# A change to a kernel

A Trainium2 kernel in raw Bass. Each change is traced through the code before it is run; then its result is given, and at the end why.

## The inputs

The reference program's inputs, by name, type and shape:

~~~text
L0_attn_x: float16 [4, 512, 512]
L0_attn_Wq: float16 [512, 512]
L0_attn_Wk: float16 [512, 128]
L0_attn_Wv: float16 [512, 128]
L0_attn_Wo: float16 [512, 512]
L0_ffn_SU_ug: float32 [512]
L0_ffn_SU_dp: float32 [2048]
L0_ffn_Wscale_ug: float32 [4096]
L0_ffn_Wscale_dp: float32 [512]
L0_ffn_W_up: float32 [2048, 512]
L0_ffn_W_gate: float32 [2048, 512]
L0_ffn_W_down: float32 [512, 2048]
L1_attn_Wq: float32 [384, 512]
L1_attn_Wk: float32 [384, 512]
L1_attn_Wv: float32 [384, 512]
L1_attn_Wo: float32 [512, 384]
L1_attn_Wb: float32 [6, 512]
L1_attn_Wa: float32 [6, 512]
L1_attn_Wg: float32 [384, 512]
L1_attn_conv_q: float32 [384, 4]
L1_attn_conv_k: float32 [384, 4]
L1_attn_conv_v: float32 [384, 4]
L1_attn_o_norm_w: float32 [64]
L1_attn_A_log: float32 [6]
L1_attn_dt_bias: float32 [6]
L1_ffn_up_weight: float32 [2048, 512]
L1_ffn_down_weight: float32 [512, 2048]
L1_ffn_up_scale: float32 [2048]
L1_ffn_down_scale: float32 [512]
L1_ffn_output_scale: float32 [1]
~~~

## The kernel

This version passes the check below. Parts that the changes do not touch are left out, as marked.

~~~python
import concourse.bass as bass
from concourse import mybir
from contextlib import ExitStack
F32 = mybir.dt.float32
F16 = mybir.dt.float16
I32 = mybir.dt.int32
ALU = mybir.AluOpType
ACT = mybir.ActivationFunctionType
AX = mybir.AxisListType
P = 128
B, T, D = 4, 512, 512
KT = D // P
TT = T // P
NT = B * TT
NH, NKV = 32, 8
G = NH // NKV
DH = D // NH
VW = 2 * DH
SC = G * TT
INTER = 2048
FT = INTER // P
UG = 2 * FT
NCH = UG // 4
RAISE = 16.0
NU = B * NKV
STEPS = SC // 2
BSTEPS = NKV * STEPS
LAG = 9
SLOTS = 4
OT = KT + 1
FFN_STEP = 32
DOWN_END = (8, 16, 24, 32)
# ... lines 33 to 43 stand in the diff
        b, m = t // BSTEPS, t % BSTEPS
        if t % STEPS == 0 and 0 < t <= NU * STEPS:
            order.append(("mT", t // STEPS - 1))
        if t % 16 == Q_STEP and t // 16 + 1 < NU // 2:
            order.append(("q", t // 16 + 1))
        if m == V_STEP and b + 1 < B:
            order.append(("v", b + 1))
        if m == K_STEP and b + 1 < B:
            order.append(("k", b + 1))
        if b and m in OUT_STEP:
            order.append(("wo", (b - 1) * TT + OUT_STEP.index(m)))
    return {k: n for n, k in enumerate(order)}
def layer0(nc, d, x1_dram):
    ctx = ExitStack()
    with ctx:
        def sb(name, shape, dt):
            return ctx.enter_context(nc.sbuf_tensor(name, shape, dt))
        def sem(name):
            return ctx.enter_context(nc.semaphore(name))
        bank = [ctx.enter_context(nc.psum_tensor(f"bank{i}", [P, 512], F32)) for i in range(8)]
        SA, SB, OB, GB, MISC = bank[0:2], bank[2:4], bank[4], bank[5:7], bank[7]
        ident = sb("ident", [P, P], F16)
# ... lines 66 to 71 stand in the diff
        wo = sb("wo", [P, KT, D], F16)
        ug_hi = sb("ug_hi", [P, KT, 2 * INTER], F16)
        ug_lo = sb("ug_lo", [P, KT, 2 * INTER], F16)
        dn = sb("dn", [P, FT, D], F32)
        su_raw = sb("su_raw", [P, KT], F32)
        sud = sb("sud", [P, FT], F32)
        sudn = sb("sudn", [P, FT], F32)
        wsc = sb("wsc", [P, UG], F32)
        wsd = sb("wsd", [P, D], F32)
        amax = sb("amax", [P, 1 + NCH], F32)
        amaxa = sb("amaxa", [P, 1 + NCH], F32)
        powr = sb("powr", [P, 1 + NCH], F32)
        invp = sb("invp", [P, 1 + NCH], F32)
        sun = sb("sun", [P, KT], F32)
        suc = sb("suc", [P, 2, KT], F32)
        usc = sb("usc", [P, UG], F32)
        gsc = sb("gsc", [P, FT], F32)
        hsc = sb("hsc", [P, FT], F32)
        xnT = sb("xnT", [P, KT, B * T], F16)
        st = sb("st", [P, NT, 6], F32)
        mv = sb("mv", [P, NT, 2], F32)
        sd = sb("sd", [P, NT], F32)
# ... lines 94 to 102 stand in the diff
        kst = sb("kst", [P, T], F16)
        qB = sb("qB", [P, 2, T], F16)
        mS = sb("mS", [P, 2, TT, P], F16)
        probs = sb("probs", [P, 2 * G, T], F16)
# ... lines 107 to 109 left out
        otok = sb("otok", [P, SC, 32], F16)
        oT = sb("oT", [P, OT, T], F16)
        tg = sb("tg", [P, T], F32)
        fd = sb("fd", [P, 2, D], F32)
# ... lines 114 to 157 stand in the diff
                sp.wait_ge(S["mb_took"], MB["k", b] + 1)
                if u < SLOTS:
                    sp.wait_ge(S["slots_set"], 2)
                else:
                    sp.wait_ge(S["sb_ps"], (u - SLOTS + 1) * SC)
                for j in range(G):
                    r = 64 * (u % 2) + DH * j
                    sp.dma_start(qs[32 * j:32 * j + DH, slot, :], qst[r:r + DH, u // 2 % 2, :]).then_inc(S[f"heads_in{slot}"], 16)
# ... lines 166 to 173 stand in the diff
                    tt = OUT_STEP.index(m)
                    n = b * TT + tt
                    if n >= 2:
# ... lines 177 to 181 left out
                    sp.wait_ge(S["x1_ready"], n + 1)
                    sp.dma_start(x1_dram[b, tt], x1[:, tt % 2, :]).then_inc(S[f"x1_out{tt % 2}"], 16)
            sp.wait_ge(S["x1_out0"], 16 * NT // 2)
# ... lines 185 to 213 stand in the diff
                v.tensor_scalar(amaxa[:, c:c + 1], amaxa[:, c:c + 1], 1e-30, None, ALU.max).then_inc(S["pow_a"], 1)
                v.wait_ge(S["pow_a"], 3 * c + 1)
                v.tensor_scalar(powr[:, c:c + 1].bitcast(I32), amaxa[:, c:c + 1].bitcast(I32), 0x7F800000, None,
                                ALU.bitwise_and).then_inc(S["pow_a"], 1)
                v.wait_ge(S["pow_a"], 3 * c + 2)
                v.reciprocal(invp[:, c:c + 1], powr[:, c:c + 1]).then_inc(S["pow_a"], 1)
                v.wait_ge(S["pow_a"], 3 * c + 3)
            v.tensor_reduce(amax[:, 0:1], su_raw[:, :], AX.X, ALU.max,
                            apply_absolute_value=True).then_inc(S["amax_ready"], 1)
            power_of_two(0)
# ... lines 224 to 286 stand in the diff
                qt, j = divmod(i, G)
                v.tensor_reduce(mS[:, u % 2, qt, 32 * j + DH:32 * j + DH + 1], SA[n % 2][:, :], AX.X,
                                ALU.max).then_inc(S["max_done"], 1)
            def q_aug(u):
                v.wait_ge(S["mb_full"], MB["mT", u] + 1)
                v.wait_ge(S[f"heads_in{u % SLOTS}"], 128 * (u // SLOTS + 1))
                if u >= 2:
                    v.wait_ge(S["sb_ps"], (u - 1) * SC)
                v.tensor_tensor(qB[:, u % 2, :], qs[:, u % SLOTS, :], MISC[:, :].bitcast(F16)[:, 0:T],
# ... lines 296 to 305 stand in the diff
                                       ALU.mult, ALU.mult).then_inc(S["gb_took"], 1)
            def to_tokens(u):
                v.wait_ge(S["pv_done"], (u + 1) * TT)
# ... lines 309 to 311 left out
            def divide(u):
                g = u % NKV
                v.wait_ge(S["o_free"], u + 1)
                v.reciprocal(rl[:, :].rearrange("p (c d) -> p c d", d=1), oblk[:, :, DH:DH + 1]).then_inc(S["rl_ready"], 1)
# ... lines 316 to 321 left out
            def to_features(u):
                pair = u // 2
                v.wait_ge(S["o_done"], u + 1)
                if pair >= OT:
# ... lines 326 to 333 stand in the diff
            def second_gate(n):
                v.wait_ge(S["th_ready"], n + 1)
                v.scalar_tensor_tensor(th[:, n % 2, :], th[:, n % 2, :], 1.0, fd[:, n % 2, :],
                                       ALU.add, ALU.mult).then_inc(S["g2_done"], 1)
            def gated(n):
                v.wait_ge(S["g2_done"], n + 1)
                v.wait_ge(S["mb_full"], MB["wo", n] + 1)
                v.scalar_tensor_tensor(fd[:, n % 2, :], MISC[:, :], 0.5, th[:, n % 2, :],
                                       ALU.mult, ALU.mult).then_inc(S["mb_took"], 1)
            def residual(n):
                v.wait_ge(S["mb_took"], MB["wo", n] + 1)
# ... lines 345 to 357 stand in the diff
                    up_mul((t - 2) // BSTEPS, ((t - 2) % BSTEPS - FFN_STEP) // 2)
                if t % STEPS == 0 and 0 < t <= NU * STEPS:
                    q_aug(t // STEPS - 1)
                if t % STEPS == 2 and 0 <= t // STEPS - 2 < NU:
# ... lines 362 to 370 left out
                if b and m - 1 in OUT_STEP:
                    gated((b - 1) * TT + OUT_STEP.index(m - 1))
                if b and m - 2 in OUT_STEP:
# ... lines 374 to 405 stand in the diff
                    for slot in range(SLOTS):
                        a.wait_ge(S[f"heads_in{slot}"], 128 * (b * NKV // SLOTS))
                a.activation(kst[:, :], MISC[:, :], ACT.Copy).then_inc(S["mb_took"], 1)
            def evict_q(i):
                a.wait_ge(S["mb_full"], MB["q", i] + 1)
# ... lines 411 to 413 left out
                a.activation(qst[:, i % 2, :], MISC[:, :], ACT.Copy).then_inc(S["mb_took"], 1)
            def evict_v(b):
                a.wait_ge(S["mb_full"], MB["v", b] + 1)
                if b >= 2:
                    a.wait_ge(S["pv_done"], (b - 1) * NKV * TT)
                a.activation(vaug[:, b % 2, :, :, 0:DH], MISC[:, :].rearrange("p (t g c) -> p t g c", t=TT, g=NKV),
                             ACT.Copy).then_inc(S["mb_took"], 1)
            def exps(n):
                a.wait_ge(S["sb_ps"], n + 1)
                if n >= 2 * G:
                    a.wait_ge(S["pv_done"], n // G - 1)
# ... lines 425 to 449 stand in the diff
                if t % 16 == Q_STEP + 1 and t // 16 + 1 < NU // 2:
                    evict_q(t // 16 + 1)
                if m == V_STEP + 1 and b + 1 < B:
                    evict_v(b + 1)
                if m == K_STEP + 1 and b + 1 < B:
                    evict_k(b + 1)
                if b and m - 1 in DOWN_END:
# ... lines 457 to 491 stand in the diff
                pe.wait_ge(S["mb_took"], MB["q", i])
                b, tile = divmod(i, KT)
                for kt in range(KT):
                    mm = pe.matmul(MISC[:, :], wq[:, kt, tile * P:(tile + 1) * P], xnb(b, kt), start=kt == 0, stop=kt == KT - 1)
                mm.then_inc(S["mb_full"], 1)
            def project_k(b):
                if b:
                    pe.wait_ge(S["mb_took"], MB["k", b])
# ... lines 500 to 502 left out
            def project_v(b):
                pe.wait_ge(S["mb_took"], MB["v", b])
                for tt in range(TT):
                    for kt in range(KT):
                        mm = pe.matmul(MISC[:, tt * P:(tt + 1) * P], xnT[:, kt, b * T + tt * P:b * T + (tt + 1) * P],
                                       wv[:, kt, :], start=kt == 0, stop=kt == KT - 1)
                mm.then_inc(S["mb_full"], 1)
            def project_o(n):
# ... lines 511 to 516 stand in the diff
                mm.then_inc(S["mb_full"], 1)
            def turn_maxima(u):
                pe.wait_ge(S["mb_took"], MB["mT", u])
                pe.wait_ge(S["max_done"], (u + 1) * SC)
                bk = MISC[:, :].bitcast(F16)
                for qt in range(TT):
                    mm = pe.transpose(bk[:, qt * P:(qt + 1) * P], mS[:, u % 2, qt, :], ident[:, :])
                mm.then_inc(S["mb_full"], 1)
            def score_a(n):
                u, i = divmod(n, SC)
                qt, j = divmod(i, G)
                pe.matmul(SA[n % 2][:, :], qs[32 * j:32 * j + 32, u % SLOTS, qt * P:(qt + 1) * P],
                          ks[32 * j:32 * j + 32, u % SLOTS, :], start=True, stop=True).then_inc(S["sa_ps"], 1)
# ... lines 530 to 534 left out
            def four_scores(t):
# ... lines 536 to 539 left out
                if second and (t - LAG) % STEPS == 0:
                    pe.wait_ge(S["mb_took"], MB["mT", (t - LAG) // STEPS] + 1)
# ... lines 542 to 551 left out
            def weigh(w):
# ... lines 553 to 557 left out
                if kt == 0 and g == 0:
                    pe.wait_ge(S["mb_took"], MB["v", b] + 1)
                for j in range(G):
                    mm = pe.matmul(OB[32 * j:32 * j + 32, :], vaug[:, b % 2, kt, g, :], probs[:, (G * w + j) % (2 * G), :],
# ... lines 562 to 571 stand in the diff
                mm = pe.matmul(GB[n % 2][:, :], w[:, kt, col:col + P], xnb(b, kt), start=r == 0, stop=r == 2 * KT - 1)
# ... lines 573 to 602 stand in the diff
                    project_v(b + 1)
                if m == K_STEP and b + 1 < B:
                    project_k(b + 1)
# ... lines 606 to 617 left out
LEVELS = (4, 5, 6)
SYS = LH * NB
ORDER = (3, 4, 5, 0, 1, 2, 6, 7, 8)
# ... lines 621 to 625 left out
HT = 2048 // P
# ... lines 627 to 632 left out
        for tt in range(TT):
# ... lines 634 to 637 left out
        for tt in range(TT + 1):
# ... lines 639 to 655 left out
def layer1(nc, d, x1_dram, lt_dram, s_dram, t_dram, out_dram):
    VI, AI = bank_order()
    ctx = ExitStack()
    with ctx:
        def sb(name, shape, dt=F32):
            return ctx.enter_context(nc.sbuf_tensor(name, shape, dt))
        def sem(name):
            return ctx.enter_context(nc.semaphore(name))
# ... lines 664 to 668 left out
        ident, upto, after, ones = (cmat[:, i, :] for i in range(4))
# ... lines 670 to 676 left out
        up = sb("up", [P, KT, 2048], F16)
        down = sb("down", [P, HT, D], F16)
# ... lines 679 to 694 left out
        st = sb("l1_st", [P, TT, 6])
        mv = sb("l1_mv", [P, TT, 2])
        rs0 = sb("rs0", [P, TT])
        rs = sb("l1_rs", [P, TT])
# ... lines 699 to 716 left out
        def quadrants(i):
            half = big[:, i].rearrange("p h c -> p (h c)")
# ... lines 719 to 729 left out
        fd, th, sqf, ba = ca, ct, yT[:, 0, :], yT[0:2 * LH, 1, :]
# ... lines 731 to 757 left out
        S = {n: sem("l1_" + n) for n in sum(OWN.values(), []) + [
            "const", "w_in0", "w_in1", "wo_in", "up_in0", "up_in1", "dn_in0", "dn_in1",
            "turns", "m_h", "m_r", "m_a", "m_p", "un_r", "w1h_r", "w1l_r", "up_r", "down_r",
            "pads", "usn_r", "dsc_r", "negA_r", "onw_r"]}
# ... lines 762 to 772 left out
        def _(sp):
            def load_x(n):
                sp.dma_start(xb, x1_dram[n].rearrange("t p n -> p t n")).then_inc(S["xb_in"], 16)
            load_x(0)
            for i in range(2):
                sp.dma_start(wst[:, 2 * i:2 * i + 2], d["w1"][:, 2 * i:2 * i + 2]).then_inc(S[f"w_in{i}"], 16)
# ... lines 779 to 786 left out
            sp.dma_start(dnst[0], d["downw"][:, 0:HT // 2]).then_inc(S["dn_in0"], 16)
            sp.wait_ge(S["up_r"], 1)
            sp.dma_start(dnst[1], d["downw"][:, HT // 2:]).then_inc(S["dn_in1"], 16)
            sp.dma_start(wo1[:, :, :], d["wo1"]).then_inc(S["wo_in"], 16)
            for b in range(B):
# ... lines 792 to 810 left out
                for par in range(2):
                    sp.dma_start(ssol[par * SYS:(par + 1) * SYS],
                                 s_dram.rearrange("(s q h) (b i) -> q (h b) s i", s=2, q=2, i=BS)[par]).then_inc(S["s_in"], 16)
# ... lines 814 to 837 left out
            sp.wait_ge(S["out0"], 16 * B * TT // 2)
            sp.wait_ge(S["out1"], 16 * B * TT // 2)
        @block.gpsimd
        def _(pool):
# ... lines 842 to 844 left out
            def rsqrt_var(n):
                pool.wait_ge(S["rs0_r"], n + 1)
                pool.tensor_tensor(rs[:, :], rs0[:, :], expo[:, 0:TT], ALU.pow).then_inc(S["rs_r"], 1)
# ... lines 848 to 858 left out
            def hidden(b, ht):
# ... lines 860 to 863 left out
                pool.tensor_tensor(hid[:, 1, ht, :], r32s[ht % 2][:, :], hid[:, 0, ht, :], ALU.subtract).then_inc(S["hid_r"], 1)
# ... lines 865 to 926 left out
        def _(v):
# ... lines 928 to 981 left out
            for b in range(B):
# ... lines 983 to 987 left out
                def conv(m):
                    n = b * NM + m
                    v.wait_ge(S["a_took"], AI[b, "pre", m] + 1)
                    src, c, cm = pre[:, m % 2, :], cas[m % 3], ORDER[m]
# ... lines 992 to 1164 left out
                    v.scalar_tensor_tensor(fd[:, :], take("wo", tt)[:, :], 0.5, th[:, :], ALU.mult, ALU.mult).then_inc(S["v_took"], 1)
# ... lines 1166 to 1169 left out
        def _(a):
            def turn_x(n, kts):
                for kt in kts:
                    a.wait_ge(S["a_full"], AI[n, "xT", kt] + 1)
                    a.activation(xT[:, kt, :, :].rearrange("p a b -> p (a b)"), abank[AI[n, "xT", kt] % 3][:, :].bitcast(F16), ACT.Copy).then_inc(S["a_took"], 1)
# ... lines 1175 to 1298 left out
        def _(pe):
            pe.wait_ge(S["const"], 16 * 12)
            def turn_x(n, kts):
                for kt in kts:
                    past(pe, "a_took", AI[n, "xT", kt] - 2)
                    pe.wait_ge(S["xl_r"], (n + 1) * TT)
                    bk = abank[AI[n, "xT", kt] % 3][:, :].bitcast(F16)
                    for i, t in enumerate((xh, xl)):
                        for tt in range(TT):
                            mm = pe.transpose(bk[:, i * T + tt * P:i * T + (tt + 1) * P], t[:, tt, kt * P:(kt + 1) * P], ident16[:, :])
                    mm.then_inc(S["a_full"], 1)
            turn_x(0, range(KT))
            for b in range(B):
# ... lines 1312 to 1395 left out
                for tt in range(TT):
# ... lines 1397 to 1410 left out
                    if tt == 1:
                        bk = afill("sT")
                        pe.wait_ge(S["small_r"], b * 5 + 3)
                        pe.transpose(bk[0:TT * LH, 0:P], sn.rearrange("p t h -> p (t h)"), ident).then_inc(S["a_full"], 1)
# ... lines 1415 to 1427 left out
                for tt in range(TT + 1):
# ... lines 1429 to 1433 left out
                    def product_X(lv):
# ... lines 1435 to 1437 left out
                        else:
                            pe.wait_ge(S["v_took"], VI[b, "Y", tt, lv - 1] + 1)
# ... lines 1440 to 1449 left out
                    def products_Y(lv):
                        fill, full, E, qs = ((vfill, "v_full", E4, 2), (afill, "a_full", E5, 1))[lv - LEVELS[0]]
# ... lines 1452 to 1454 left out
                        else:
                            pe.wait_ge(S["v_took"], VI[b, "YT", tt, lv - 1] + 1)
                        pe.wait_ge(S["v_took"], VI[b, "X", tt, lv] + 1)
# ... lines 1458 to 1532 left out
                for tt in range(TT):
# ... lines 1534 to 1544 left out
                    if tt == 0:
                        turn_y(TT - 1)
                        pe.wait_ge(S["wo_in"], 16)
# ... lines 1548 to 1554 left out
def host_layout(i):
# ... lines 1556 to 1567 left out
    wo = a["L0_attn_Wo"].reshape(KT, 2, G, DH, D).transpose(0, 2, 1, 3, 4)
    o["wo"] = c(rows(wo.reshape(D, D)))
    ug = np.concatenate([a["L0_ffn_W_up"], a["L0_ffn_W_gate"]], 0).T
# ... lines 1571 to 1593 left out
    o["blocks"] = c((r[:, None] % HD // BS == np.arange(HD)[None, :] // BS).astype(np.float32))
    o["hsel"] = c((np.arange(P)[:, None] // HD == np.arange(2)[None, :]).astype(np.float32))
    o["ident16"] = np.eye(P, dtype=np.float16)
    had = np.array([[1.0]], np.float32)
# ... lines 1598 to 1603 stand in the diff
    return o
def kernel(**inputs):
    import numpy as np
# ... lines 1607 to 1621 left out
~~~

## The check

Each version is built for the chip and then run in the instruction-level simulator with its race detector on. The run must end, and the outputs must be finite and agree with the reference within bounds. A version can fail by a data race, a semaphore race, a deadlock, NaN or inf, wrong values, a read of memory that it has not written, or a refusal by the build. The simulator fills memory that was never written with NaN and refuses most reads of bytes that still belong to an earlier tile.

## Change 1, to the kernel above

~~~diff
--- before.py
+++ after.py
@@ -33,11 +33,38 @@
 OUT_STEP = (17, 19, 28, 35)
 Q_STEP, V_STEP, K_STEP = 5, 43, 49
 TEND = B * BSTEPS + OUT_STEP[-1] + 4
-def gb_gate(b, ft):
-    return b * (2 * FT + TT) + 2 * ft
-def gb_down(n):
-    b, tt = divmod(n, TT)
-    return gb_gate(b, FT) + tt
+CHUNKS = (0, 4, 1, 5, 2, 6, 3, 7)
+PREP = 1
+DN_STEP = 28
+DN_ORDER = (0, 2, 3, 4, 5, 6, 7, 1)
+def gb_order():
+    order = [("xnT", n) for n in range(B * KT)]
+    for t in range(TEND):
+        b, m = t // BSTEPS, t % BSTEPS
+        if 0 <= t - PREP - 2 < NCH * KT:
+            order.append(("ug", t - PREP - 2))
+        if 0 <= t - DN_STEP < FT // 2:
+            order += [("dn", 2 * (t - DN_STEP)), ("dn", 2 * (t - DN_STEP) + 1)]
+        if b and m < FFN_STEP and m % 8 == 0:
+            order.append(("down", (b - 1) * TT + m // 8))
+        if b < B and m >= FFN_STEP:
+            order.append(("gu", b, m - FFN_STEP))
+    return {k: n for n, k in enumerate(order)}
+def dn_slots():
+    where, spare, steps = list(range(FT)), FT, []
+    for half in (0, 1):
+        for lv in range(3):
+            for a in range(8 * half, 8 * half + 8):
+                if not a >> lv & 1:
+                    steps.append((where[a], where[a + (1 << lv)], spare))
+                    where[a + (1 << lv)], spare = spare, where[a + (1 << lv)]
+    for a in DN_ORDER:
+        steps.append((where[a], where[a + 8], spare))
+        where[a + 8], spare = spare, where[a + 8]
+    home = [spare if w == FT else w for w in where]
+    return steps, where, home
+DN_STEPS, DN_FROM, DN_HOME = dn_slots()
+DN_TURN = [ft for a in DN_ORDER for ft in (a, a + 8)]
 def misc_order():
     order = [("k", 0), ("q", 0), ("v", 0)]
     for t in range(TEND):
@@ -66,6 +93,7 @@
         onecol = sb("onecol", [P, 1], F32)
         epscol = sb("epscol", [P, 1], F32)
         had = sb("had", [P, P], F32)
+        nhad = sb("nhad", [P, P], F32)
         wq = sb("wq", [P, KT, NH * DH], F16)
         wk = sb("wk", [P, KT, NKV * DH], F16)
         wv = sb("wv", [P, KT, NKV * DH], F16)
@@ -94,9 +122,8 @@
         rs = sb("rs", [P, NT], F32)
         h = sb("h", [P, FT, T], F32)
         hflat = h[:, :, :].rearrange("p a b -> p (a b)")
-        wbuf = [hflat[:, i * 2048:(i + 1) * 2048].rearrange("p (k n) -> p k n", k=KT) for i in range(2)]
-        bfly = hflat[:, 4096:6144].rearrange("p (k n) -> p k n", k=KT)
-        bout = hflat[:, 6144:8192].rearrange("p (k n) -> p k n", k=KT)
+        bfly = [hflat[:, i * 2048:(i + 1) * 2048].rearrange("p (k n) -> p k n", k=KT) for i in range(2)]
+        wbuf = [hflat[:, i * 2048:(i + 1) * 2048].rearrange("p (k n) -> p k n", k=KT) for i in range(2, 4)]
         qs = sb("qs", [P, SLOTS, T], F16)
         ks = sb("ks", [P, SLOTS, T], F16)
         qst = sb("qst", [P, 2, T], F16)
@@ -114,44 +141,46 @@
         th = sb("th", [P, 2, D], F32)
         xres = sb("xres", [P, 2, D], F16)
         x1 = th
-        dflat = dn[:, :, :].rearrange("p a b -> p (a b)").bitcast(F16).rearrange("p (i t n) -> p i t n", i=2, t=NT)
-        x16, xn = dflat[:, 0], dflat[:, 1]
+        def x16(b):
+            return ug_lo[:, :, CHUNKS[2 * b] * 512:(CHUNKS[2 * b] + 1) * 512]
+        def xn(b):
+            return ug_lo[:, :, CHUNKS[2 * b + 1] * 512:(CHUNKS[2 * b + 1] + 1) * 512]
+        def dn_slot(i):
+            return dn[:, i, :] if i < FT else fd[:, 0, :]
         S = {n: sem(n) for n in (
-            "x_in0", "x_in1", "x_in2", "x_in3", "const_in", "w_in0", "w_in1", "dn_in", "proj_in", "scal_in",
-            "stats", "mvr", "sd_ready", "rs_ready", "xn_ready", "xnT_ps", "xnT_ready",
-            "amax_ready", "amax_all", "pow_a", "pow_b", "suc_ready", "bf1", "bf2", "ug_ps", "ug_hi_ready", "ug_lo_ready",
-            "sc_ready", "dbf", "dn_ps", "dn_ready", "init", "slots_set", "heads_in0", "heads_in1", "heads_in2", "heads_in3",
+            "x_in0", "x_in1", "x_in2", "x_in3", "const_in", "w_in0", "w_in1", "dn_in0", "dn_in1", "proj_in", "wo_in", "had_in", "scal_in",
+            "stats", "mvr", "sd_ready", "rs_ready", "xn_ready",
+            "amax_ready", "amax_all", "pow_a", "pow_b", "suc_ready", "bf1", "ug_hi_ready", "sc_ready", "dbf", "dn_ready",
+            "init", "slots_set", "heads_in0", "heads_in1", "heads_in2", "heads_in3",
             "sa_ps", "max_done", "sb_ps", "p_ready", "pv_done", "o_free", "rl_ready", "o_done", "oT_ready",
             "mb_full", "mb_took", "gb_full", "gb_took", "tanh_ready", "th_ready", "g2_done",
             "x1_ready", "x1_out0", "x1_out1", "xres_in0", "xres_in1")}
-        MB = misc_order()
+        MB, GO = misc_order(), gb_order()
         block = ctx.enter_context(nc.Block())
         @block.sync
         def _(sp):
-            for b in range(B):
-                sp.dma_start(x16[:, b * TT:(b + 1) * TT, :],
-                             d["x"][b].rearrange("(t p) n -> p t n", p=P)).then_inc(S[f"x_in{b}"], 16)
+            def load_x(b):
+                sp.dma_start(x16(b), d["x"][b].rearrange("(t p) n -> p t n", p=P)).then_inc(S[f"x_in{b}"], 16)
+            def load_chunk(p):
+                if p >= 2:
+                    sp.wait_ge(S["bf1"], (p - 1) * 2)
+                    sp.wait_ge(S["amax_ready"], p)
+                sp.dma_start(wbuf[p % 2], d["ug"][CHUNKS[p]]).then_inc(S[f"w_in{p % 2}"], 16)
+            load_x(0)
             sp.dma_start(ident[:, :], d["ident16"]).then_inc(S["const_in"], 16)
-            sp.dma_start(had[:, :], d["had"]).then_inc(S["const_in"], 16)
             sp.dma_start(onecol[:, :], d["onecol"]).then_inc(S["const_in"], 16)
+            sp.dma_start(wk[:, :, :], d["wk"]).then_inc(S["proj_in"], 16)
+            sp.dma_start(wq[:, :, :], d["wq"]).then_inc(S["proj_in"], 16)
+            sp.dma_start(wv[:, :, :], d["wv"]).then_inc(S["proj_in"], 16)
+            for b in range(1, B):
+                load_x(b)
+            sp.dma_start(had[:, :], d["had"]).then_inc(S["had_in"], 16)
+            sp.dma_start(nhad[:, :], d["nhad"]).then_inc(S["had_in"], 16)
             sp.dma_start(su_raw[:, :], d["su_ug"]).then_inc(S["scal_in"], 16)
             sp.dma_start(sud[:, :], d["su_dp"]).then_inc(S["scal_in"], 16)
             sp.dma_start(wsc[:, :], d["wscale_ug"]).then_inc(S["scal_in"], 16)
             sp.dma_start(wsd[:, :], d["wscale_dp"].partition_broadcast(P)).then_inc(S["scal_in"], 16)
-            def load_down():
-                sp.wait_ge(S["xnT_ps"], NT)
-                sp.dma_start(dn[:, :, :], d["down"]).then_inc(S["dn_in"], 16)
-            for c in range(NCH):
-                if c == 4:
-                    load_down()
-                if c >= 2:
-                    sp.wait_ge(S["bf1"], (c - 1) * 2)
-                    sp.wait_ge(S["amax_ready"], c)
-                sp.dma_start(wbuf[c % 2], d["ug"][c]).then_inc(S[f"w_in{c % 2}"], 16)
-            sp.dma_start(wq[:, :, :], d["wq"]).then_inc(S["proj_in"], 16)
-            sp.dma_start(wk[:, :, :], d["wk"]).then_inc(S["proj_in"], 16)
-            sp.dma_start(wv[:, :, :], d["wv"]).then_inc(S["proj_in"], 16)
-            sp.dma_start(wo[:, :, :], d["wo"]).then_inc(S["proj_in"], 16)
+            load_chunk(0)
             def load_heads(u):
                 b, g, slot = u // NKV, u % NKV, u % SLOTS
                 sp.wait_ge(S["mb_took"], MB["q", u // 2] + 1)
@@ -166,8 +195,15 @@
                     sp.dma_start(ks[32 * j:32 * j + DH, slot, :], kst[DH * g:DH * g + DH, :]).then_inc(S[f"heads_in{slot}"], 16)
             load_heads(0)
             load_heads(1)
+            load_chunk(1)
             for t in range(TEND):
                 b, m = t // BSTEPS - 1, t % BSTEPS
+                if t in (1, 3):
+                    sp.dma_start(dn[:, 4 * (t - 1):4 * (t - 1) + 8, :], d["down"][:, 4 * (t - 1):4 * (t - 1) + 8, :]).then_inc(S[f"dn_in{t // 2}"], 16)
+                if t == 5:
+                    sp.dma_start(wo[:, :, :], d["wo"]).then_inc(S["wo_in"], 16)
+                if (t - PREP - 2) % 4 == 0 and 2 <= (t - PREP - 2) // 4 + 2 < NCH:
+                    load_chunk((t - PREP - 2) // 4 + 2)
                 if t % STEPS == STEPS - 2 and 1 < t // STEPS + 2 < NU:
                     load_heads(t // STEPS + 2)
                 if b >= 0 and m in OUT_STEP:
@@ -185,29 +221,54 @@
             sp.wait_ge(S["x1_out1"], 16 * NT // 2)
         @block.gpsimd
         def _(pool):
+            pool.memset(epscol[:, :], 1e-5).then_inc(S["init"], 1)
+            pool.memset(qs[:, :, :], 0.0).then_inc(S["slots_set"], 1)
             pool.memset(mS[:, :, :, :], 0.0).then_inc(S["init"], 1)
             pool.memset(vaug[:, :, :, :, :], 1.0).then_inc(S["init"], 1)
-            pool.memset(epscol[:, :], 1e-5).then_inc(S["init"], 1)
-            pool.memset(qs[:, :, :], 0.0).then_inc(S["slots_set"], 1)
-            for c in range(1 + NCH):
+            def all_reduce(c):
                 pool.wait_ge(S["amax_ready"], c + 1)
                 pool.partition_all_reduce(amaxa[:, c:c + 1], amax[:, c:c + 1], P,
                                           bass.bass_isa.ReduceOp.max).then_inc(S["amax_all"], 1)
+            def dn_pair(k):
+                if k in (0, 12):
+                    pool.wait_ge(S[f"dn_in{k // 12}"], 16)
+                a, b, spare = DN_STEPS[k]
+                if k:
+                    pool.wait_ge(S["dbf"], 2 * k)
+                pool.tensor_tensor(dn_slot(spare), dn_slot(a), dn_slot(b), ALU.subtract).then_inc(S["dbf"], 1)
+                pool.tensor_tensor(dn_slot(a), dn_slot(a), dn_slot(b), ALU.add).then_inc(S["dbf"], 1)
+            all_reduce(0)
+            all_reduce(1)
+            for p in range(1, NCH):
+                all_reduce(1 + p)
+                for k in range(5 * (p - 1), min(5 * p, len(DN_STEPS))):
+                    dn_pair(k)
         @block.vector
         def _(v):
-            for tt in range(NT):
-                if tt % TT == 0:
-                    v.wait_ge(S[f"x_in{tt // TT}"], 16)
-                v.bn_stats(st[:, tt, :], x16[:, tt, :]).then_inc(S["stats"], 1)
-            for tt in range(NT):
-                v.wait_ge(S["stats"], tt + 1)
-                v.bn_aggr(mv[:, tt, :], st[:, tt, :]).then_inc(S["mvr"], 1)
-            v.wait_ge(S["sd_ready"], 1)
-            v.reciprocal(rs[:, :], sd[:, :]).then_inc(S["rs_ready"], 1)
-            v.wait_ge(S["rs_ready"], 1)
-            for tt in range(NT):
-                v.tensor_scalar(xn[:, tt, :], x16[:, tt, :], mv[:, tt, 0:1], rs[:, tt:tt + 1],
-                                ALU.subtract, ALU.mult).then_inc(S["xn_ready"], 1)
+            def statistics(b):
+                v.wait_ge(S[f"x_in{b}"], 16)
+                for tt in range(TT):
+                    v.bn_stats(st[:, b * TT + tt, :], x16(b)[:, tt, :]).then_inc(S["stats"], 1)
+                for tt in range(b * TT, (b + 1) * TT):
+                    v.wait_ge(S["stats"], tt + 1)
+                    v.bn_aggr(mv[:, tt, :], st[:, tt, :]).then_inc(S["mvr"], 1)
+            def normalise(b):
+                bs = slice(b * TT, (b + 1) * TT)
+                v.wait_ge(S["sd_ready"], b + 1)
+                v.reciprocal(rs[:, bs], sd[:, bs]).then_inc(S["rs_ready"], 1)
+                v.wait_ge(S["rs_ready"], b + 1)
+                for tt in range(TT):
+                    n = b * TT + tt
+                    v.tensor_scalar(xn(b)[:, tt, :], x16(b)[:, tt, :], mv[:, n, 0:1], rs[:, n:n + 1],
+                                    ALU.subtract, ALU.mult).then_inc(S["xn_ready"], 1)
+            statistics(0)
+            statistics(1)
+            normalise(0)
+            statistics(2)
+            normalise(1)
+            statistics(3)
+            normalise(2)
+            normalise(3)
             v.wait_ge(S["scal_in"], 16 * 4)
             def power_of_two(c):
                 v.wait_ge(S["amax_all"], c + 1)
@@ -224,63 +285,41 @@
             v.tensor_scalar(sun[:, :], su_raw[:, :], invp[:, 0:1], RAISE, ALU.mult, ALU.mult).then_inc(S["pow_b"], 1)
             v.tensor_scalar(sudn[:, :], sud[:, :], float(INTER) ** -0.5, None, ALU.mult).then_inc(S["sc_ready"], 1)
             v.wait_ge(S["pow_b"], 1)
-            def low_halves(c):
-                for kt in range(KT):
-                    n = KT * c + kt
-                    v.wait_ge(S["ug_hi_ready"], n + 1)
-                    v.scalar_tensor_tensor(ug_lo[:, kt, c * 512:(c + 1) * 512], bank[n % 4][:, :],
-                                           suc[:, c % 2, kt:kt + 1], ug_hi[:, kt, c * 512:(c + 1) * 512],
-                                           ALU.mult, ALU.subtract).then_inc(S["ug_lo_ready"], 1)
-            for c in range(NCH):
-                par = c % 2
-                w = wbuf[par]
-                v.wait_ge(S[f"w_in{par}"], 16 * (c // 2 + 1))
-                v.tensor_reduce(amax[:, 1 + c:2 + c], w, AX.XY, ALU.max,
+            def chunk_max(p):
+                v.wait_ge(S[f"w_in{p % 2}"], 16 * (p // 2 + 1))
+                v.tensor_reduce(amax[:, 1 + p:2 + p], wbuf[p % 2], AX.XY, ALU.max,
                                 apply_absolute_value=True).then_inc(S["amax_ready"], 1)
-                if c:
-                    v.wait_ge(S["bf2"], 2 * c)
-                wp = w.rearrange("p (a s) n -> p a s n", s=2)
-                tp = bfly.rearrange("p (a s) n -> p a s n", s=2)
+            def chunk_pairs(p):
+                if p >= 2:
+                    v.wait_ge(S["gb_full"], GO["ug", KT * (p - 2) + KT - 1] + 1)
+                wp = wbuf[p % 2].rearrange("p (a s) n -> p a s n", s=2)
+                tp = bfly[p % 2].rearrange("p (a s) n -> p a s n", s=2)
                 v.tensor_tensor(tp[:, :, 0, :], wp[:, :, 0, :], wp[:, :, 1, :], ALU.add).then_inc(S["bf1"], 1)
                 v.tensor_tensor(tp[:, :, 1, :], wp[:, :, 0, :], wp[:, :, 1, :], ALU.subtract).then_inc(S["bf1"], 1)
-                if c:
-                    low_halves(c - 1)
-                    v.wait_ge(S["ug_ps"], KT * c)
-                v.wait_ge(S["bf1"], 2 * (c + 1))
-                v.tensor_tensor(bout[:, 0:2, :], bfly[:, 0:2, :], bfly[:, 2:4, :], ALU.add).then_inc(S["bf2"], 1)
-                v.tensor_tensor(bout[:, 2:4, :], bfly[:, 0:2, :], bfly[:, 2:4, :], ALU.subtract).then_inc(S["bf2"], 1)
-                power_of_two(c + 1)
-                if c > 1:
-                    v.wait_ge(S["ug_hi_ready"], KT * (c - 1))
-                    v.wait_ge(S["ug_lo_ready"], KT * (c - 1))
-                v.tensor_scalar(suc[:, par, :], sun[:, :], invp[:, c + 1:c + 2], None, ALU.mult).then_inc(S["suc_ready"], 1)
-                v.tensor_scalar(usc[:, 4 * c:4 * c + 4], wsc[:, 4 * c:4 * c + 4], powr[:, c + 1:c + 2],
+            def chunk_scales(p):
+                c, par = CHUNKS[p], p % 2
+                power_of_two(p + 1)
+                if p > 1:
+                    v.wait_ge(S["gb_took"], GO["ug", KT * (p - 2) + KT - 1] + 1)
+                v.tensor_scalar(suc[:, par, :], sun[:, :], invp[:, p + 1:p + 2], None, ALU.mult).then_inc(S["suc_ready"], 1)
+                v.tensor_scalar(usc[:, 4 * c:4 * c + 4], wsc[:, 4 * c:4 * c + 4], powr[:, p + 1:p + 2],
                                 float(D) ** -0.5 / RAISE, ALU.mult, ALU.mult).then_inc(S["sc_ready"], 1)
-                v.wait_ge(S["sc_ready"], 2 * c + 2)
-                v.wait_ge(S["suc_ready"], c + 1)
+                v.wait_ge(S["sc_ready"], 2 * p + 2)
+                v.wait_ge(S["suc_ready"], p + 1)
                 v.tensor_scalar(usc[:, 4 * c:4 * c + 4], usc[:, 4 * c:4 * c + 4], powr[:, 0:1],
                                 None, ALU.mult).then_inc(S["sc_ready"], 1)
-            low_halves(NCH - 1)
-            v.wait_ge(S["sc_ready"], 2 * NCH + 1)
-            v.tensor_scalar(gsc[:, :], usc[:, FT:UG], 0.5, None, ALU.mult).then_inc(S["sc_ready"], 1)
-            v.scalar_tensor_tensor(hsc[:, :], usc[:, 0:FT], 0.5, usc[:, FT:UG], ALU.mult, ALU.mult).then_inc(S["sc_ready"], 1)
-            v.wait_ge(S["dn_in"], 16)
-            v.wait_ge(S["xnT_ps"], NT)
-            v.wait_ge(S["ug_ps"], KT * NCH)
-            src, dst = dn, h
-            for lv in range(3):
-                a = src[:, :, :].rearrange("p (a s c) n -> p a s (c n)", s=2, c=1 << lv)
-                o = dst[:, :, :].rearrange("p (a s c) n -> p a s (c n)", s=2, c=1 << lv)
-                if lv:
-                    v.wait_ge(S["dbf"], 2 * lv)
-                v.tensor_tensor(o[:, :, 0, :], a[:, :, 0, :], a[:, :, 1, :], ALU.add).then_inc(S["dbf"], 1)
-                v.tensor_tensor(o[:, :, 1, :], a[:, :, 0, :], a[:, :, 1, :], ALU.subtract).then_inc(S["dbf"], 1)
-                src, dst = dst, src
-            v.wait_ge(S["dbf"], 6)
-            for i in range(0, FT // 2, 2):
-                lo, hi = slice(i, i + 2), slice(i + FT // 2, i + FT // 2 + 2)
-                v.tensor_tensor(dn[:, lo, :], h[:, lo, :], h[:, hi, :], ALU.add).then_inc(S["dbf"], 1)
-                v.tensor_tensor(dn[:, hi, :], h[:, lo, :], h[:, hi, :], ALU.subtract).then_inc(S["dbf"], 1)
+            def low_half(n):
+                p, kt = divmod(n, KT)
+                c, k = CHUNKS[p], GO["ug", n]
+                v.wait_ge(S["ug_hi_ready"], n + 1)
+                v.wait_ge(S["gb_took"], k)
+                v.scalar_tensor_tensor(ug_lo[:, kt, c * 512:(c + 1) * 512], GB[k % 2][:, :],
+                                       suc[:, p % 2, kt:kt + 1], ug_hi[:, kt, c * 512:(c + 1) * 512],
+                                       ALU.mult, ALU.subtract).then_inc(S["gb_took"], 1)
+            def gate_scales():
+                v.wait_ge(S["sc_ready"], 2 * NCH + 1)
+                v.tensor_scalar(gsc[:, :], usc[:, FT:UG], 0.5, None, ALU.mult).then_inc(S["sc_ready"], 1)
+                v.scalar_tensor_tensor(hsc[:, :], usc[:, 0:FT], 0.5, usc[:, FT:UG], ALU.mult, ALU.mult).then_inc(S["sc_ready"], 1)
             def row_max(n):
                 v.wait_ge(S["sa_ps"], n + 1)
                 u, i = divmod(n, SC)
@@ -296,10 +335,13 @@
                                 ALU.subtract).then_inc(S["mb_took"], 1)
             def gate_mul(b, ft):
                 v.wait_ge(S["tanh_ready"], b * FT + ft + 1)
-                n = gb_gate(b, ft)
+                n = GO["gu", b, 2 * ft]
+                v.wait_ge(S["gb_took"], n)
                 v.scalar_tensor_tensor(tg[:, :], tg[:, :], 1.0, GB[n % 2][:, :], ALU.add, ALU.mult).then_inc(S["gb_took"], 1)
             def up_mul(b, ft):
-                n = gb_gate(b, ft) + 1
+                n = GO["gu", b, 2 * ft + 1]
+                if b == 0 and ft == 0:
+                    v.wait_ge(S["sc_ready"], 2 * NCH + 3)
                 v.wait_ge(S["gb_took"], n)
                 v.wait_ge(S["gb_full"], n + 1)
                 v.scalar_tensor_tensor(h[:, ft, :], GB[n % 2][:, :], hsc[:, ft:ft + 1], tg[:, :],
@@ -326,8 +368,9 @@
                     v.wait_ge(S["mb_full"], MB["wo", ((pair - OT) // KT) * TT + TT - 1] + 1)
                 v.transpose(oT[:, pair % OT, :], otok[:, :, :].rearrange("p c d -> p (c d)")).then_inc(S["oT_ready"], 1)
             def scale_down(n):
-                k = gb_down(n)
+                k = GO["down", n]
                 v.wait_ge(S["gb_full"], k + 1)
+                v.wait_ge(S["gb_took"], k)
                 if n >= 2:
                     v.wait_ge(S["x1_ready"], n - 1)
                 v.tensor_tensor(fd[:, n % 2, :], GB[k % 2][:, :], wsd[:, :], ALU.mult).then_inc(S["gb_took"], 1)
@@ -345,13 +388,22 @@
                 v.wait_ge(S[f"xres_in{n % 2}"], 16 * (n // 2 + 1))
                 v.tensor_tensor(x1[:, n % 2, :], fd[:, n % 2, :], xres[:, n % 2, :], ALU.add).then_inc(S["x1_ready"], 1)
             v.wait_ge(S["init"], 3)
-            v.wait_ge(S["dn_ready"], FT)
-            v.wait_ge(S["sc_ready"], 2 * NCH + 3)
             for t in range(TEND):
                 b, m = t // BSTEPS, t % BSTEPS
+                if 0 <= t - PREP - 3 < NCH * KT:
+                    low_half(t - PREP - 3)
                 if t < NU * STEPS:
                     row_max(2 * t)
                     row_max(2 * t + 1)
+                p, r = divmod(t - PREP, 4)
+                if r == 2 and 0 <= p < NCH:
+                    chunk_scales(p)
+                    if p == NCH - 1:
+                        gate_scales()
+                if r == 0 and 0 <= p < NCH:
+                    chunk_max(p)
+                if r == 1 and 0 <= p < NCH:
+                    chunk_pairs(p)
                 if b < B and m > FFN_STEP and m % 2:
                     gate_mul(b, (m - FFN_STEP) // 2)
                 if t > FFN_STEP + 1 and (t - 2) // BSTEPS < B and (t - 2) % BSTEPS >= FFN_STEP and t % 2 == 0:
@@ -374,32 +426,34 @@
                     residual((b - 1) * TT + OUT_STEP.index(m - 2))
         @block.scalar
         def _(a):
-            a.wait_ge(S["init"], 3)
-            a.wait_ge(S["mvr"], NT)
-            a.activation(sd[:, :], mv[:, :, 1], ACT.Sqrt, bias=epscol[:, :]).then_inc(S["sd_ready"], 1)
-            for b in range(B):
+            a.wait_ge(S["const_in"], 32)
+            a.wait_ge(S["slots_set"], 1)
+            a.activation(ks[:, :, :], qs[:, :, :], ACT.Identity, bias=onecol[:, :]).then_inc(S["slots_set"], 1)
+            a.wait_ge(S["init"], 1)
+            def deviations(b):
+                bs = slice(b * TT, (b + 1) * TT)
+                a.wait_ge(S["mvr"], (b + 1) * TT)
+                a.activation(sd[:, bs], mv[:, bs, 1], ACT.Sqrt, bias=epscol[:, :]).then_inc(S["sd_ready"], 1)
+            def evict_x(b):
                 for kt in range(KT):
                     n = b * KT + kt
-                    a.wait_ge(S["xnT_ps"], n + 1)
-                    a.activation(xnT[:, kt, b * T:(b + 1) * T], bank[4 + n % 4][:, :].bitcast(F16)[:, 0:T],
-                                 ACT.Copy).then_inc(S["xnT_ready"], 1)
-            for c in range(NCH):
-                a.wait_ge(S["suc_ready"], c + 1)
-                for kt in range(KT):
-                    n = KT * c + kt
-                    a.wait_ge(S["ug_ps"], n + 1)
-                    a.activation(ug_hi[:, kt, c * 512:(c + 1) * 512], bank[n % 4][:, :], ACT.Copy,
-                                 scale=suc[:, c % 2, kt:kt + 1]).then_inc(S["ug_hi_ready"], 1)
-            a.wait_ge(S["sc_ready"], 1)
-            for n in range(FT):
-                q, r = divmod(n, 4)
-                ft = 2 * q + r % 2 + (FT // 2) * (r // 2)
-                a.wait_ge(S["dn_ps"], n + 1)
-                a.activation(dn[:, ft, :], bank[4 + n % 4][:, :], ACT.Copy,
-                             scale=sudn[:, ft:ft + 1]).then_inc(S["dn_ready"], 1)
-            a.wait_ge(S["const_in"], 48)
-            a.wait_ge(S["sc_ready"], 2 * NCH + 3)
-            a.activation(ks[:, :, :], qs[:, :, :], ACT.Identity, bias=onecol[:, :]).then_inc(S["slots_set"], 1)
+                    a.wait_ge(S["gb_full"], n + 1)
+                    a.activation(xnT[:, kt, b * T:(b + 1) * T], GB[n % 2][:, :].bitcast(F16)[:, 0:T],
+                                 ACT.Copy).then_inc(S["gb_took"], 1)
+            def high_half(n):
+                p, kt = divmod(n, KT)
+                c, k = CHUNKS[p], GO["ug", n]
+                a.wait_ge(S["suc_ready"], p + 1)
+                a.wait_ge(S["gb_full"], k + 1)
+                a.activation(ug_hi[:, kt, c * 512:(c + 1) * 512], GB[k % 2][:, :], ACT.Copy,
+                             scale=suc[:, p % 2, kt:kt + 1]).then_inc(S["ug_hi_ready"], 1)
+            def evict_dn(n):
+                ft, k = DN_TURN[n], GO["dn", n]
+                a.wait_ge(S["sc_ready"], 1)
+                a.wait_ge(S["gb_full"], k + 1)
+                a.wait_ge(S["gb_took"], k)
+                a.activation(dn[:, DN_HOME[ft], :], GB[k % 2][:, :], ACT.Copy,
+                             scale=sudn[:, ft:ft + 1]).then_inc(S["gb_took"], 1)
             def evict_k(b):
                 a.wait_ge(S["mb_full"], MB["k", b] + 1)
                 if b:
@@ -425,25 +479,40 @@
                 a.activation(probs[:, n % (2 * G), :], SB[n % 2][:, :], ACT.Exp,
                              scale=float(DH) ** -0.5).then_inc(S["p_ready"], 1)
             def tanh_gate(b, ft):
-                n = gb_gate(b, ft)
+                n = GO["gu", b, 2 * ft]
+                if b == 0 and ft == 0:
+                    a.wait_ge(S["sc_ready"], 2 * NCH + 3)
                 a.wait_ge(S["gb_full"], n + 1)
                 if ft:
-                    a.wait_ge(S["gb_took"], n)
+                    a.wait_ge(S["gb_took"], GO["gu", b, 2 * ft - 1] + 1)
                 elif b:
-                    a.wait_ge(S["gb_took"], gb_gate(b - 1, FT))
+                    a.wait_ge(S["gb_took"], GO["gu", b - 1, 2 * FT - 1] + 1)
                 a.activation(tg[:, :], GB[n % 2][:, :], ACT.Tanh, scale=gsc[:, ft:ft + 1]).then_inc(S["tanh_ready"], 1)
             def tanh_down(n):
-                a.wait_ge(S["gb_took"], gb_down(n) + 1)
+                a.wait_ge(S["gb_took"], GO["down", n] + 1)
                 if n >= 2:
                     a.wait_ge(S[f"x1_out{n % 2}"], 16 * (n // 2))
                 a.activation(th[:, n % 2, :], fd[:, n % 2, :], ACT.Tanh, scale=0.5).then_inc(S["th_ready"], 1)
+            deviations(0)
+            deviations(1)
+            evict_x(0)
+            deviations(2)
             evict_k(0)
             evict_q(0)
+            deviations(3)
+            a.wait_ge(S["init"], 3)
             evict_v(0)
+            for b in range(1, B):
+                evict_x(b)
             for t in range(TEND):
                 b, m = t // BSTEPS, t % BSTEPS
                 if b < B and m > FFN_STEP and m % 2:
                     tanh_gate(b, (m - FFN_STEP) // 2)
+                if 0 <= t - PREP - 2 < NCH * KT:
+                    high_half(t - PREP - 2)
+                if 0 <= t - DN_STEP < FT // 2:
+                    evict_dn(2 * (t - DN_STEP))
+                    evict_dn(2 * (t - DN_STEP) + 1)
                 if 0 <= t - LAG < NU * STEPS:
                     exps(2 * (t - LAG))
                     exps(2 * (t - LAG) + 1)
@@ -457,35 +526,32 @@
                     tanh_down((b - 1) * TT + DOWN_END.index(m - 1))
         @block.tensor
         def _(pe):
-            pe.wait_ge(S["const_in"], 48)
-            for b in range(B):
+            pe.wait_ge(S["const_in"], 32)
+            def turn_x(b):
                 pe.wait_ge(S["xn_ready"], (b + 1) * TT)
                 for kt in range(KT):
                     n = b * KT + kt
-                    if n >= 4:
-                        pe.wait_ge(S["xnT_ready"], n - 3)
-                    bk = bank[4 + n % 4][:, :].bitcast(F16)
+                    if n >= 2:
+                        pe.wait_ge(S["gb_took"], n - 1)
+                    bk = GB[n % 2][:, :].bitcast(F16)
                     for tt in range(TT):
-                        mm = pe.transpose(bk[:, tt * P:(tt + 1) * P], xn[:, b * TT + tt, kt * P:(kt + 1) * P], ident[:, :])
-                    mm.then_inc(S["xnT_ps"], 1)
-            for c in range(NCH):
-                pe.wait_ge(S["bf2"], 2 * (c + 1))
-                for kt in range(KT):
-                    n = KT * c + kt
-                    if n >= 4:
-                        pe.wait_ge(S["ug_lo_ready"], n - 3)
-                    pe.matmul(bank[n % 4][:, :], had[:, :], bout[:, kt, :], start=True, stop=True).then_inc(S["ug_ps"], 1)
-            pe.wait_ge(S["xnT_ready"], NT)
-            for n in range(FT):
-                q, r = divmod(n, 4)
-                ft = 2 * q + r % 2 + (FT // 2) * (r // 2)
-                pe.wait_ge(S["dbf"], 6 + 2 * q + 1 + r // 2)
-                if n >= 4:
-                    pe.wait_ge(S["dn_ready"], n - 3)
-                pe.matmul(bank[4 + n % 4][:, :], had[:, :], dn[:, ft, :], start=True, stop=True).then_inc(S["dn_ps"], 1)
-            pe.wait_ge(S["proj_in"], 64)
-            pe.wait_ge(S["dn_ready"], FT)
-            pe.wait_ge(S["ug_lo_ready"], KT * NCH)
+                        mm = pe.transpose(bk[:, tt * P:(tt + 1) * P], xn(b)[:, tt, kt * P:(kt + 1) * P], ident[:, :])
+                    mm.then_inc(S["gb_full"], 1)
+            def transform_ug(n):
+                p, o = divmod(n, KT)
+                k = GO["ug", n]
+                if n == 0:
+                    pe.wait_ge(S["had_in"], 32)
+                pe.wait_ge(S["gb_took"], k - 1)
+                pe.wait_ge(S["bf1"], 2 * (p + 1))
+                pe.matmul(GB[k % 2][:, :], had[:, :], bfly[p % 2][:, o % 2, :], start=True, stop=False)
+                pe.matmul(GB[k % 2][:, :], (had, nhad)[o // 2][:, :], bfly[p % 2][:, 2 + o % 2, :],
+                          start=False, stop=True).then_inc(S["gb_full"], 1)
+            def transform_dn(n):
+                ft, k = DN_TURN[n], GO["dn", n]
+                pe.wait_ge(S["gb_took"], k - 1)
+                pe.wait_ge(S["dbf"], 2 * (len(DN_STEPS) - 7 + n // 2))
+                pe.matmul(GB[k % 2][:, :], had[:, :], dn_slot(DN_FROM[ft]), start=True, stop=True).then_inc(S["gb_full"], 1)
             def xnb(b, kt):
                 return xnT[:, kt, b * T:(b + 1) * T]
             def project_q(i):
@@ -511,6 +577,8 @@
                 b, tt = divmod(n, TT)
                 pe.wait_ge(S["mb_took"], MB["wo", n])
                 pe.wait_ge(S["oT_ready"], (b + 1) * KT)
+                if n == 0:
+                    pe.wait_ge(S["wo_in"], 16)
                 for kt in range(KT):
                     mm = pe.matmul(MISC[:, :], oT[:, (b * KT + kt) % OT, tt * P:(tt + 1) * P], wo[:, kt, :],
                                    start=kt == 0, stop=kt == KT - 1)
@@ -562,10 +630,12 @@
                                    start=kt == 0, stop=kt == TT - 1)
                 mm.then_inc(S["pv_done"], 1)
             def ffn_mm(b, c, r):
-                n = gb_gate(b, 0) + c
+                n = GO["gu", b, c]
                 ft, up = divmod(c, 2)
-                if r == 0 and n >= 2:
+                if r == 0:
                     pe.wait_ge(S["gb_took"], n - 1)
+                    if b == 0 and ft % 4 == 0:
+                        pe.wait_ge(S["gb_took"], GO["ug", 4 * (2 * (ft // 4) + 1 - up) + KT - 1] + 1)
                 kt, part = divmod(r, 2)
                 w = (ug_hi, ug_lo)[part]
                 col = ft * P + (0 if up else INTER)
@@ -573,30 +643,40 @@
                 if r == 2 * KT - 1:
                     mm.then_inc(S["gb_full"], 1)
             def down_mm(n, ft):
-                k = gb_down(n)
+                k = GO["down", n]
                 if ft == 0:
                     pe.wait_ge(S["gb_took"], k - 1)
-                    pe.wait_ge(S["gb_took"], gb_gate(n // TT, FT))
-                mm = pe.matmul(GB[k % 2][:, :], h[:, ft, n % TT * P:(n % TT + 1) * P], dn[:, ft, :], start=ft == 0, stop=ft == FT - 1)
+                    pe.wait_ge(S["gb_took"], GO["gu", n // TT, 2 * FT - 1] + 1)
+                mm = pe.matmul(GB[k % 2][:, :], h[:, ft, n % TT * P:(n % TT + 1) * P], dn[:, DN_HOME[ft], :], start=ft == 0, stop=ft == FT - 1)
                 if ft == FT - 1:
                     mm.then_inc(S["gb_full"], 1)
+            turn_x(0)
+            pe.wait_ge(S["proj_in"], 48)
+            pe.wait_ge(S["gb_took"], KT)
             project_k(0)
             project_q(0)
             project_v(0)
+            for b in range(1, B):
+                turn_x(b)
             for t in range(TEND):
                 b, m = t // BSTEPS, t % BSTEPS
                 if t < NU * STEPS + LAG:
                     four_scores(t)
                 if t % 2 and t > LAG and (t - LAG - 2) // 2 < NU * TT:
                     weigh((t - LAG - 2) // 2)
+                if t % STEPS == 0 and 0 < t <= NU * STEPS:
+                    turn_maxima(t // STEPS - 1)
+                if 0 <= t - PREP - 2 < NCH * KT:
+                    transform_ug(t - PREP - 2)
+                if 0 <= t - DN_STEP < FT // 2:
+                    transform_dn(2 * (t - DN_STEP))
+                    transform_dn(2 * (t - DN_STEP) + 1)
                 for half in range(2):
                     if b and m < FFN_STEP:
                         down_mm((b - 1) * TT + m // 8, 2 * (m % 8) + half)
                     if b < B and m >= FFN_STEP:
                         for r in range(KT * half, KT * half + KT):
                             ffn_mm(b, m - FFN_STEP, r)
-                    if half == 0 and t % STEPS == 0 and 0 < t <= NU * STEPS:
-                        turn_maxima(t // STEPS - 1)
                 if t % 16 == Q_STEP and t // 16 + 1 < NU // 2:
                     project_q(t // 16 + 1)
                 if m == V_STEP and b + 1 < B:
@@ -1598,6 +1678,7 @@
     while had.shape[0] < P:
         had = np.block([[had, had], [had, -had]])
     o["had"] = c(had.astype(np.float32))
+    o["nhad"] = c(-had.astype(np.float32))
     one = np.zeros((P, 1), np.float32)
     one[DH::32] = 1.0
     o["onecol"] = one
~~~

### Trace

1. Hunks in order.
- Top: `gb_order`, `dn_slots`, `CHUNKS`, `PREP`, `DN_STEP` replace `gb_gate`/`gb_down`.
- Buffers: `nhad` is new. `bfly` becomes two buffers in `hflat[0:4096]`, `wbuf` moves to 4096..8191, and `bout` goes. `x16(b)`/`xn(b)` now live in `ug_lo`. Slot 16 of `dn_slot` is `fd[:, 0]`.
- Semaphores: `xnT_ps`, `ug_ps`, `dn_ps`, `bf2` and others go; `gb_full`/`gb_took` count every fill of GB (banks 5, 6).
- SP: loads reordered, chunks and `dn` loaded inside the t loop.
- Pool: memsets reordered, the down butterfly added.
- DVE: statistics per batch, chunk work and `low_half` inside the loop.
- ACT: `deviations`, `evict_x`, `high_half`, `evict_dn`.
- PE: `turn_x`, `transform_ug` (two matmuls), `transform_dn`; `turn_maxima` moves ahead of the FFN halves.
- Host: `o["nhad"]`.

2. Space. Do 512 more bytes fit? ident, columns, had and nhad 1288; wq..wo 10240; ug_hi, ug_lo, dn 98304; scales 2768; xnT 16384; st..rs 640; h 32768; qs..probs 23552; otok..xres 18432. That is 204376. Lines 107 to 109 are left out; `vaug` (4096), `oblk` (about 2048) and `rl` (64) by their use give about 210584, below about 208 KiB by some 2 KB.

3. Startup. ACT waits `const_in` 32, exactly the two DMAs on it; `had` has its own semaphore, awaited in full at `had_in` 32. Pool's first `init` increment is the `epscol` memset, so ACT's `init` 1 covers the Sqrt bias. `slots_set` is 1 from Pool; ACT waits for it before its own increment to 2, so increments are ordered. `vaug` is protected by `init` 3 before `evict_v(0)`, and `mS` by DVE's wait.
Can the preamble cycle? DVE `normalise(1)` needs `sd_ready` 2, which ACT gives before `evict_x(0)`; `normalise(3)` needs `deviations(3)`, which follows `evict_q(0)`; PE reaches project_q after `turn_x(0)`, which needs `normalise(0)` and ACT's `evict_x(0)`. `project_k(0)` waits `gb_took` 4, so its xnT is evicted. No cycle.

4. Aliases in `ug_lo`. x16(b) holds chunks 0,1,2,3 and xn(b) chunks 4,5,6,7. `low_half(0)` writes chunk 0, read earlier only by DVE; PE awaited that read's `xn_ready` before ug, and `low_half` waits `ug_hi_ready`. `low_half(4)` writes chunk 4 = xn(0), read by PE transposes. It waits `ug_hi_ready`, which followed `gb_full`; matmuls complete in program order on PE, and every `turn_x` was issued before ug. That closes it.

5. `bfly`/`wbuf`. chunk_pairs(p) waits `gb_full` of ug 4(p-2)+3 before rewriting `bfly[p%2]`. load_chunk(p) waits `bf1` 2(p-1) and `amax_ready` p: amax_ready is 1 for su, then p for chunk p-2, so both reads of the old wbuf are over. up_mul(0,0) writes h[0] at t=34; bfly[0]'s last reader, ug 27, was at t=30 and lies before gu0 in the gb chain. h[4] comes at t=42, after ug 31. `wbuf` is read only by DVE, and those reads are covered by PE's `bf1` wait, behind which comes the `gb_full` that `up_mul` awaits before it writes h[8..15].

6. Butterfly values. The old second stage is bout[o] = bfly[o%2] ± bfly[2+o%2]. PE now sums had·bfly[o%2] and (had or nhad)·bfly[2+o%2] in one group, start then stop, with nothing else in that bank. Same linear result; nhad is -had.

7. Down butterfly slots, by hand. Half 0: first steps (0,1,16), (2,3,1), (4,5,3), (6,7,5); after three levels where = 0,16,7,2,5,4,3,1, spare 6. Half 1 starts at step 12, where `dn_in1` is awaited, writes 6 first, and ends at where[8..15] = 8,6,15,10,13,12,11,9, spare 14. Last level, order 0,2..7,1: where[8]=14, 10→8, 11→15, 12→10, 13→13, 14→12, 15→11, 9→9, spare 6. Only ft=1 sits in slot 16; its home is 6, and it is turned at n=14, after step 31, the last reader of slot 6. Homes are all distinct. Each pair writes spare = a-b, then a = a+b, which itself reads a and overwrites it in place; `dbf` 2k separates pairs. Could an evict hit a later spare? Spares are old b slots not yet final, so no. 32 steps fit in 7×5.

8. `fd[:,0]` is next written by scale_down(0), which waits `gb_full` of down 0. PE had waited `dbf` 64 before, so both Pool and PE uses precede it.

9. gb_took order. evict_x takes counts 1..16 on ACT alone. low_half, evict_dn, gate_mul, up_mul and scale_down each wait gb_took at least their own index before incrementing, so increments from ACT and DVE are serial. PE waits k-1, that is, the fill two earlier, same bank.

10. Scale buffers. `suc[p%2]` is rewritten after gb_took of ug 4(p-2)+3, whose low_half followed its high_half. sc_ready: 1 + 2p + 1 = 2p+2 after the first usc write; 17 before gsc, 19 after hsc, and tanh_gate(0,0) and up_mul(0,0) wait 19. ffn_mm for ft=0: c=0 waits ug 7 (p=1, chunk 4, gate), c=1 waits ug 3 (chunk 0, up); ft=12 gate waits p=7. The columns match.

11. Deadlock, dense region. Fills: t=32: ug29, dn8, dn9, gu0; t=33: ug30, dn10, dn11, gu1; t=34: ug31, dn12, dn13, gu2; t=35: dn14, dn15, gu3.
- t=32: PE dn9 needs ug29 taken, by low_half(29) at the head of DVE t=33. DVE t=32 must pass q_aug(3), needing mT 3; `turn_maxima` now stands before the transforms, so it is supplied. gu0 needs dn8, taken by ACT t=32.
- t=33: dn10 needs gu0 taken: gate_mul(0,0) at DVE t=33, after row_max(66), whose four_scores was issued earlier. tanh_gate heads ACT t=33. dn11 needs ug30: low_half(30) at DVE t=34.
- t=34: dn12 needs gu1: up_mul(0,0) at DVE t=34, which waits dn11 taken by ACT t=33. dn13 needs ug31: DVE t=35; DVE's t%8==2 work needs pv_done 12, given by weigh(11) at PE t=33.
- t=35: dn15 needs gu2: gate_mul(0,1), whose tanh is at the head of ACT t=35.
Each closes without a cycle.

12. First and last chunk. ug0 at PE t=3 needs bf1 2 (DVE t=2); high_half(0) needs chunk_scales(0), DVE t=3, after row_max with scores already issued. chunk_scales(7) at t=31 needs all_reduce(8), behind Pool pairs up to 29, which need only DMAs and dbf. Pair 31 follows it and serves PE at t=35. SP's load_chunk(7) at t=23 needs DVE t=22.

13. `wo_in` is awaited before project_o(0); later batches' xnT are covered by the ug waits. down_mm waits the last gu of its batch, after all evict_dn.

14. Weighing: no fault was found. The riskiest new access is Pool and ACT reusing dn slots, with fd as the spare, closed by `pe.wait_ge(S["dbf"], 2 * (len(DN_STEPS) - 7 + n // 2))`; the tight gb interleaving at t=28..35 comes next. The forecast is a pass, with residual risk in left-out lines.

Verdict before the run: it passes the check (chance of passing: 83 in 100).

### Result

The version passed the check. It also gave the right result on a Trainium2 chip.

## Why change 1 passed

A near version deadlocked:

~~~text
DeadlockException: Deadlock detected!
simulate(): machine quiescent with 6 timeline(s) still parked — deadlock:
  Core 0: PE waits for ACT, ACT waits for DVE, DVE waits for PE.
  Core 0: PE is stuck at I-5555 (EventSemaphore, just before kernel.py:554): gb_took (Sem146) is 53 and must be >= 54. ACT I-3281 (Activation, kernel.py:455) would add 1, but ACT is stuck at it; 154 more instructions would add to it.
  Core 0: ACT is stuck at I-3281 (Activation, kernel.py:455): gb_took (Sem146) is 53 and must be >= 54. DVE I-1115 (TensorScalarPtr, kernel.py:316) would add 1, but comes 3 instructions after I-1111, where DVE is stuck; 154 more instructions would add to it.
[cut]
~~~

From that version to this one:

~~~diff
--- before.py
+++ after.py
@@ -665,4 +665,6 @@
                 if t % 2 and t > LAG and (t - LAG - 2) // 2 < NU * TT:
                     weigh((t - LAG - 2) // 2)
+                if t % STEPS == 0 and 0 < t <= NU * STEPS:
+                    turn_maxima(t // STEPS - 1)
                 if 0 <= t - PREP - 2 < NCH * KT:
                     transform_ug(t - PREP - 2)
@@ -676,6 +678,4 @@
                         for r in range(KT * half, KT * half + KT):
                             ffn_mm(b, m - FFN_STEP, r)
-                    if half == 0 and t % STEPS == 0 and 0 < t <= NU * STEPS:
-                        turn_maxima(t // STEPS - 1)
                 if t % 16 == Q_STEP and t // 16 + 1 < NU // 2:
                     project_q(t // 16 + 1)
~~~

The place most likely to break is t=32, where the PE, ACT and DVE feed one another inside one step. By the fill order, ug29 has index 53, dn8 54, dn9 55 and gu0 56.

- The PE's dn9 waits for `gb_took` 54, so it needs ug29 taken.
- `evict_dn(8)` on ACT also waits for 54.
- Only `low_half(29)` on DVE, at t=33, gives that count.
- Before it DVE runs `q_aug(3)`, whose `v.wait_ge(S["mb_full"], MB["mT", u] + 1)` needs `turn_maxima(3)`.

This version issues `turn_maxima(t // STEPS - 1)` ahead of `transform_ug` and `transform_dn`. Its own needs, `mb_took` and `max_done` 64 (row_max 62 and 63, DVE t=31), do not depend on dn9.

The near version issued it after the first half of the FFN work, so behind dn9. Its message matches: PE and ACT both see 53 and need 54, and the missing increment comes 3 instructions after I-1111, where DVE is stuck. The wait at I-1111 is cut off; likely it is the `mb_full` wait in `q_aug(3)`. The deciding rule comes from the code: the PE's waits are met in program order, so a transpose queued behind a blocked wait cannot release the engine that would unblock it.

The trace in hindsight. The forecast was right. Step 11 decided it: "`turn_maxima` now stands before the transforms, so it is supplied" names the very dependency that deadlocks the near version. Step 2 sized `vaug`, `oblk` and `rl` from their use because their lines are left out. The pass shows that the build finds space. It also settles the doubt about the interleaving at t=28 to 35, and the right result on the chip is direct evidence there.

To carry over. When a change puts more fills into a shared bank rotation, follow each newly added wait on the PE and check that everything the releasing engine needs first is issued by the PE ahead of that wait, particularly at steps where two periodic jobs coincide.
